# A change to a kernel

A Trainium2 kernel in Tile. Each change is traced through the code before it is run; then its result is given, and at the end why.

## The inputs

From the reference program:

~~~python
kernel_name = 'mk_adj_preln_d4_adj_256_0ea14e'
~~~

The reference program's inputs, by name, type and shape:

~~~text
x: float32 [64, 256, 256]
adj: int32 [64, 256, 256]
L0_gnn_Wq: float32 [256, 256]
L0_gnn_Wk: float32 [256, 256]
L0_gnn_Wv: float32 [256, 256]
L0_gnn_Wo: float32 [256, 256]
L0_gnn_bo: float32 [256]
L1_gnn_W: float32 [256, 256]
L1_gnn_a: float32 [512, 1]
L2_gnn_weight: float32 [3, 256, 256]
L2_gnn_w_ih: float32 [768, 256]
L2_gnn_w_hh: float32 [768, 256]
L2_gnn_b_ih: float32 [768]
L2_gnn_b_hh: float32 [768]
L3_gnn_W: float32 [256, 256]
L3_gnn_b: float32 [256]
L3_gnn_a: float32 [4, 128]
~~~

## The kernel

This version passes the check below.

~~~python
import math
from contextlib import ExitStack
import concourse.bass as bass
import concourse.tile as tile
from concourse import mybir
from concourse.masks import make_identity
from concourse._compat import with_exitstack
FP = mybir.dt.float32
I32 = mybir.dt.int32
AF = mybir.ActivationFunctionType
ALU = mybir.AluOpType
AX = mybir.AxisListType
P = 128
EPS = 1e-5
BIG = 3.0e38
FILL0 = -1.0e9
FILL = -9.0e15
ALPHA = 0.2
@with_exitstack
def tile_adj_preln_d4(
    ctx: ExitStack,
    tc: tile.TileContext,
    x: bass.AP,
    adj: bass.AP,
    wq: bass.AP,
    wk: bass.AP,
    wv: bass.AP,
    wo: bass.AP,
    bo: bass.AP,
    w1: bass.AP,
    a1: bass.AP,
    ggw: bass.AP,
    w_ih: bass.AP,
    w_hh: bass.AP,
    b_ih: bass.AP,
    b_hh: bass.AP,
    w3: bass.AP,
    b3: bass.AP,
    a3: bass.AP,
    out: bass.AP,
):
    nc = tc.nc
    B, N, D = x.shape
    NL = ggw.shape[0]
    H0, H3 = 8, a3.shape[0]
    D0, C3 = D // H0, D // H3
    assert N == 2 * P and D == 2 * P and B % 2 == 0 and H0 == 8 and H3 == 4
    T = 4
    N2 = 2 * N
    SCALE = 1.0 / math.sqrt(D0)
    const = ctx.enter_context(tc.tile_pool(name="const", bufs=1))
    io = ctx.enter_context(tc.tile_pool(name="io", bufs=4))
    psum = ctx.enter_context(tc.tile_pool(name="psum", bufs=4, space=bass.MemoryType.PSUM))
    def bank2(name):
        return psum.tile([P, 2, 512], FP, tag="ps", name=name)
    def flat(ap):
        return ap.rearrange("p a b -> p (a b)")
    mm = nc.tensor.matmul
    def loads(p):
        xt = io.tile([P, T, D], FP, tag="x", name=f"x_{p}")
        at = io.tile([P, T, N], I32, tag="adj", name=f"adj_{p}")
        nc.sync.dma_start(xt, x[2 * p : 2 * p + 2].rearrange("g (c p) d -> p (g c) d", p=P))
        nc.sync.dma_start(at, adj[2 * p : 2 * p + 2].rearrange("g (c p) d -> p (g c) d", p=P))
        return xt, at
    loaded = {0: loads(0)}
    ident = const.tile([P, P], FP, name="ident")
    make_identity(nc, ident)
    mhalf = const.tile([P, T], FP, name="mhalf")
    nc.vector.memset(mhalf, -0.5)
    def load_w(name, w):
        t = const.tile([P, w.shape[0] // P, w.shape[1]], FP, name=name)
        nc.sync.dma_start(t, w.rearrange("(k p) o -> p k o", p=P))
        return t
    wq_sb = load_w("wq_sb", wq)
    wk_sb = load_w("wk_sb", wk)
    wv_sb = load_w("wv_sb", wv)
    wo_sb = load_w("wo_sb", wo)
    gg_sb = const.tile([P, NL, 2, D], FP, name="gg_sb")
    for l in range(NL):
        nc.sync.dma_start(gg_sb[:, l], ggw[l].rearrange("(k p) o -> p k o", p=P))
    def row_bcast(dst, vec):
        n = vec.shape[0]
        nc.sync.dma_start(
            dst, bass.AP(tensor=vec.tensor, offset=vec.offset, ap=[[0, P], [1, n]])
        )
    bo_bc = const.tile([P, D], FP, name="bo_bc")
    row_bcast(bo_bc, bo)
    w1a = const.tile([P, 2, D + 1], FP, name="w1a")
    nc.sync.dma_start(w1a[:, :, 0:D], w1.rearrange("(k p) o -> p k o", p=P))
    wa1_bc = const.tile([P, 2, P], FP, name="wa1_bc")
    w3a = const.tile([P, 2, D + H3], FP, name="w3a")
    wdst_bc = const.tile([P, 2, H3, P], FP, name="wdst_bc")
    b3a_bc = const.tile([P, D + H3], FP, name="b3a_bc")
    row_bcast(b3a_bc[:, 0:D], b3)
    wihT = const.tile([P, 2, 3 * D], FP, name="wihT")
    whhT = const.tile([P, 2, 3 * D], FP, name="whhT")
    brz = const.tile([P, 4], FP, name="brz")
    bih_sb = const.tile([P, 6], FP, name="bih_sb")
    bhh_sb = const.tile([P, 6], FP, name="bhh_sb")
    nc.sync.dma_start(bih_sb, b_ih.rearrange("(k p) -> p k", p=P))
    nc.sync.dma_start(bhh_sb, b_hh.rearrange("(k p) -> p k", p=P))
    with tc.tile_pool(name="prep", bufs=1) as prep:
        def transposed(dst, src, rows):
            n = rows // P
            for k in range(2):
                for o in range(0, n, 4):
                    m = min(4, n - o)
                    ps = bank2(f"tw_{k}_{o}")
                    for i in range(m):
                        nc.tensor.transpose(
                            ps[:, 0, i * P : (i + 1) * P],
                            src[:, o + i, k * P : (k + 1) * P],
                            ident,
                        )
                    nc.vector.tensor_copy(dst[:, k, o * P : (o + m) * P], ps[:, 0, 0 : m * P])
        for w, wT, nm in ((w_ih, wihT, "wih_sb"), (w_hh, whhT, "whh_sb")):
            t = prep.tile([P, 6, D], FP, tag="wg", bufs=2, name=nm)
            nc.sync.dma_start(t, w.rearrange("(k p) d -> p k d", p=P))
            transposed(wT, t, 3 * D)
        nc.vector.tensor_add(brz, bih_sb[:, 0:4], bhh_sb[:, 0:4])
        nc.vector.tensor_scalar_mul(brz, brz, 0.5)
        w1T = prep.tile([P, 2, D], FP, name="w1T")
        transposed(w1T, w1a, D)
        a1_sb = prep.tile([P, 2, 2], FP, name="a1_sb")
        nc.sync.dma_start(a1_sb.rearrange("p w k -> p (w k)"), a1.rearrange("(c p) e -> p (c e)", p=P))
        for f in range(2):
            ps = bank2(f"wa_{f}")
            for k in range(2):
                mm(ps[:, 0, 0:2], w1T[:, k, f * P : (f + 1) * P], a1_sb[:, :, k], start=k == 0, stop=k == 1)
            wa = prep.tile([P, 2], FP, tag="wa", bufs=2, name=f"wa_sb_{f}")
            nc.vector.tensor_copy(wa, ps[:, 0, 0:2])
            nc.vector.tensor_copy(wa1_bc[:, f, :], wa[:, 0:1].to_broadcast([P, P]))
            nc.vector.tensor_copy(w1a[:, f, D : D + 1], wa[:, 1:2])
        w3_sb = prep.tile([P, 2, D], FP, name="w3_sb")
        nc.sync.dma_start(w3_sb, w3.rearrange("(k p) o -> p k o", p=P))
        transposed(w3a, w3_sb, D)
        blk = prep.tile([P, 2, 2, H3], FP, name="blk")
        nc.vector.memset(blk, 0.0)
        for h in range(H3):
            r0 = (h * C3) % P
            for w in range(2):
                nc.sync.dma_start(
                    blk[r0 : r0 + C3, h * C3 // P, w, h : h + 1],
                    a3[h : h + 1, w * C3 : (w + 1) * C3].rearrange("o c -> c o"),
                )
        for f in range(2):
            ps = bank2(f"w3s_{f}")
            for k in range(2):
                mm(
                    ps[:, 0, 0 : 2 * H3],
                    w3_sb[:, k, f * P : (f + 1) * P],
                    blk[:, k].rearrange("p w h -> p (w h)"),
                    start=k == 0,
                    stop=k == 1,
                )
            nc.vector.tensor_copy(w3a[:, f, D : D + H3], ps[:, 0, 0:H3])
            ws = prep.tile([P, H3], FP, tag="ws", bufs=2, name=f"ws_{f}")
            nc.vector.tensor_copy(ws, ps[:, 0, H3 : 2 * H3])
            nc.vector.tensor_copy(wdst_bc[:, f], ws.unsqueeze(2).to_broadcast([P, H3, P]))
        b3_sb = prep.tile([P, 2], FP, name="b3_sb")
        nc.sync.dma_start(b3_sb, b3.rearrange("(k p) -> p k", p=P))
        b3_w = prep.tile([P, 2, P], FP, name="b3_w")
        nc.vector.tensor_copy(b3_w, b3_sb.unsqueeze(2).to_broadcast([P, 2, P]))
        blk_s = prep.tile([P, 2, H3], FP, name="blk_s")
        nc.vector.tensor_add(blk_s, blk[:, :, 0, :], blk[:, :, 1, :])
        ps = bank2("b3s")
        for k in range(2):
            mm(ps[:, 0, 0:H3], b3_w[:, k, :], blk_s[:, k, :], start=k == 0, stop=k == 1)
        nc.vector.tensor_copy(b3a_bc[:, D : D + H3], ps[:, 0, 0:H3])
    work = ctx.enter_context(tc.tile_pool(name="work", bufs=2))
    small = ctx.enter_context(tc.tile_pool(name="small", bufs=4))
    def w4(name):
        return work.tile([P, T, D], FP, tag="w4", bufs=17, name=name)
    def w4T(name):
        return w4(name).rearrange("p (a b) d -> p a (b d)", a=2)
    def w8(name):
        return work.tile([P, H0, N], FP, tag="w8", bufs=4, name=name)
    def mask(name):
        return work.tile([P, T, N], FP, tag="mask", bufs=2, name=name)
    def norm_relu_T(xt, nm):
        st = small.tile([P, T, 6], FP, tag="st", name=f"st_{nm}")
        mv = small.tile([P, T, 2], FP, tag="mv", name=f"mv_{nm}")
        for t in range(T):
            nc.vector.bn_stats(st[:, t, :], xt[:, t, :])
        for t in range(T):
            nc.vector.bn_aggr(mv[:, t, :], st[:, t, :])
        rs = small.tile([P, T], FP, tag="rs", name=f"rs_{nm}")
        nc.gpsimd.tensor_scalar_add(rs, mv[:, :, 1], EPS)
        nc.gpsimd.tensor_tensor(rs, rs, mhalf, ALU.pow)
        xn = w4(f"xn_{nm}")
        for t in range(T):
            nc.vector.tensor_scalar(
                xn[:, t, :], xt[:, t, :], mv[:, t, 0:1], rs[:, t : t + 1], ALU.subtract, ALU.mult
            )
        yield
        ps = bank2(f"psn_{nm}")
        for k in range(2):
            for t in range(T):
                nc.tensor.transpose(ps[:, k, t * P : (t + 1) * P], xn[:, t, k * P : (k + 1) * P], ident)
        hT = work.tile([P, 2, N2], FP, tag="hT", bufs=4, name=f"hT_{nm}")
        nc.scalar.activation(hT, ps, AF.Relu)
        return hT
    def token_mm(rhs, hT, ps4):
        for t in range(T):
            for k in range(2):
                mm(ps4[t], hT[:, k, t * P : (t + 1) * P], rhs[:, k, :], start=k == 0, stop=k == 1)
    def token_ps(name):
        ps = bank2(name)
        v = ps.rearrange("p a (b d) -> p (a b) d", d=D)
        return v, [v[:, t, :] for t in range(T)]
    def exp_rows(e, n, zs, nm):
        mx = small.tile([P, n], FP, tag=f"mx{n}", name=f"mx_{nm}")
        nc.vector.tensor_reduce(mx, e, AX.X, ALU.max, negate=True)
        for i in range(n):
            nc.scalar.activation(
                e[:, i, :], e[:, i, :], AF.Exp, bias=mx[:, i : i + 1], accum_out=zs[:, i : i + 1]
            )
    def layer0(xt, at, p):
        mb0 = mask(f"mb0_{p}")
        nc.vector.tensor_scalar(mb0, at, 0.0, BIG, ALU.is_gt, ALU.mult)
        nc.gpsimd.tensor_scalar_add(mb0, mb0, FILL0)
        hT = yield from norm_relu_T(xt, f"0_{p}")
        nc.gpsimd.tensor_add(xt, xt, bo_bc.unsqueeze(1).to_broadcast([P, T, D]))
        yield
        qk = []
        for w, nm in ((wq_sb, "q"), (wk_sb, "k")):
            ps = bank2(f"ps{nm}_{p}")
            for o in range(2):
                for k in range(2):
                    mm(ps[:, o, :], w[:, k, o * P : (o + 1) * P], hT[:, k, :], start=k == 0, stop=k == 1)
            t = w4T(f"{nm}T_{p}")
            nc.scalar.copy(t, ps)
            qk.append(t)
        qT, kT = qk
        psv, psv4 = token_ps(f"psv_{p}")
        token_mm(wv_sb, hT, psv4)
        v = w4(f"v_{p}")
        nc.vector.tensor_copy(v, psv)
        yield
        ctxs = w4(f"ctxs_{p}")
        def scores(t):
            g = t // 2
            s = w8(f"s_{p}_{t}")
            for half in range(2):
                ps = bank2(f"pss_{p}_{t}_{half}")
                for cc in range(2):
                    for j in range(2):
                        r = (2 * half + j) * D0
                        mm(
                            ps[:, j, cc * N : (cc + 1) * N],
                            qT[r : r + D0, cc, t * P : (t + 1) * P],
                            kT[r : r + D0, cc, g * N : (g + 1) * N],
                            start=True,
                            stop=True,
                        )
                nc.vector.scalar_tensor_tensor(
                    s[:, 4 * half : 4 * half + 4, :],
                    ps.rearrange("p a (b d) -> p (a b) d", d=N),
                    SCALE,
                    mb0[:, t : t + 1, :].to_broadcast([P, 4, N]),
                    ALU.mult,
                    ALU.min,
                )
            zs = small.tile([P, H0], FP, tag="zs8", name=f"zs0_{p}_{t}")
            exp_rows(s, H0, zs, f"0_{p}_{t}")
            return s, zs
        def attend(t, s, zs):
            g = t // 2
            pT = w8(f"pT_{p}_{t}").rearrange("p h (c d) -> p h c d", c=2)
            for half in range(2):
                ps = bank2(f"pst_{p}_{t}_{half}")
                psr = ps.rearrange("p a (b d) -> p (a b) d", d=P)
                for i in range(4):
                    for c in range(2):
                        nc.tensor.transpose(
                            psr[:, 2 * i + c, :], s[:, 4 * half + i, c * P : (c + 1) * P], ident
                        )
                dst = pT[:, 4 * half : 4 * half + 4].rearrange("p h c d -> p (h c d)")
                if half:
                    nc.scalar.copy(dst, flat(ps))
                else:
                    nc.vector.tensor_copy(dst, flat(ps))
            rz = small.tile([P, H0], FP, tag="rz8", name=f"rz0_{p}_{t}")
            nc.vector.reciprocal(rz, zs)
            ps = bank2(f"psc_{p}_{t}")
            for i in range(H0):
                h = 4 * (i % 2) + i // 2
                for c in range(2):
                    mm(
                        ps[:, 0, h * D0 : (h + 1) * D0],
                        pT[:, i, c, :],
                        v[:, 2 * g + c, h * D0 : (h + 1) * D0],
                        start=c == 0,
                        stop=c == 1,
                    )
            nc.vector.tensor_tensor(
                ctxs[:, t, :].rearrange("p (c h d) -> p c h d", c=2, d=D0),
                ps[:, 0, 0:D].rearrange("p (c h d) -> p c h d", c=2, d=D0),
                rz.rearrange("p (h c) -> p c h", c=2).unsqueeze(3).to_broadcast([P, 2, 4, D0]),
                ALU.mult,
            )
        before = None
        for t in range(T):
            now = (t, *scores(t))
            yield
            if before is not None:
                attend(*before)
                yield
            before = now
        attend(*before)
        yield
        ps = bank2(f"psct_{p}")
        for k in range(2):
            for t in range(T):
                nc.tensor.transpose(ps[:, k, t * P : (t + 1) * P], ctxs[:, t, k * P : (k + 1) * P], ident)
        cT = w4T(f"cT_{p}")
        nc.scalar.copy(cT, ps)
        yield
        pso, pso4 = token_ps(f"pso_{p}")
        token_mm(wo_sb, cT, pso4)
        nc.vector.tensor_add(xt, pso, xt)
        yield
    def layer1(xt, at, p):
        m1 = w4(f"m1_{p}")
        nc.vector.tensor_scalar(m1, at, 0.0, None, ALU.is_gt)
        yield
        ps, ps4 = token_ps(f"psm_{p}")
        for g in range(2):
            for cj in range(2):
                for ci in range(2):
                    nc.tensor.transpose(
                        ps4[2 * g + cj][:, ci * P : (ci + 1) * P],
                        m1[:, 2 * g + ci, cj * P : (cj + 1) * P],
                        ident,
                    )
        mb1 = mask(f"mb1_{p}")
        nc.vector.tensor_scalar(mb1, ps, BIG, FILL, ALU.mult, ALU.add)
        hT = yield from norm_relu_T(xt, f"1_{p}")
        yield
        psf = bank2(f"psf_{p}")
        for k in range(2):
            mm(psf[:, 0, :], wa1_bc[:, k, :], hT[:, k, :], start=k == 0, stop=k == 1)
        wh = w4(f"wh_{p}")
        f2 = small.tile([P, T], FP, tag="f2", name=f"f2_{p}")
        for g in range(2):
            ps = bank2(f"psw_{p}_{g}")
            for c in range(2):
                t = 2 * g + c
                for k in range(2):
                    mm(ps[:, c, 0 : D + 1], hT[:, k, t * P : (t + 1) * P], w1a[:, k, :], start=k == 0, stop=k == 1)
            nc.vector.tensor_copy(f2[:, 2 * g : 2 * g + 2].unsqueeze(2), ps[:, :, D : D + 1])
            nc.scalar.copy(wh[:, 2 * g : 2 * g + 2, :], ps[:, :, 0:D])
        e = w4(f"e1_{p}")
        for g in range(2):
            nc.vector.tensor_tensor(
                e[:, 2 * g : 2 * g + 2, :],
                psf[:, 0:1, g * N : (g + 1) * N].to_broadcast([P, 2, N]),
                f2[:, 2 * g : 2 * g + 2].unsqueeze(2).to_broadcast([P, 2, N]),
                ALU.add,
            )
        nc.vector.scalar_tensor_tensor(e, e, ALPHA, e, ALU.mult, ALU.max)
        nc.vector.tensor_tensor(e, e, mb1, ALU.min)
        zs = small.tile([P, T], FP, tag="zs4", name=f"zs1_{p}")
        exp_rows(e, T, zs, f"1_{p}")
        rz = small.tile([P, T], FP, tag="rz4", name=f"rz1_{p}")
        nc.vector.reciprocal(rz, zs)
        nc.vector.tensor_tensor(wh, wh, rz.unsqueeze(2).to_broadcast([P, T, D]), ALU.mult)
        yield
        ps, ps4 = token_ps(f"psh_{p}")
        for t in range(T):
            g, ci = divmod(t, 2)
            for cj in range(2):
                mm(
                    ps4[t],
                    e[:, 2 * g + cj, ci * P : (ci + 1) * P],
                    wh[:, 2 * g + cj, :],
                    start=cj == 0,
                    stop=cj == 1,
                )
        ex = w4(f"ex_{p}")
        nc.vector.tensor_scalar_min(ex, ps, 0.0)
        nc.scalar.activation(ex, ex, AF.Exp)
        nc.vector.scalar_tensor_tensor(ex, ex, -1.0, xt, ALU.add, ALU.add)
        nc.vector.scalar_tensor_tensor(xt, ps, 0.0, ex, ALU.max, ALU.add)
        yield
    def layer2(xt, at, p):
        am = mask(f"am_{p}")
        nc.vector.tensor_scalar(am, at, 0.0, None, ALU.not_equal)
        hT = yield from norm_relu_T(xt, f"2_{p}")
        yield
        for l in range(NL):
            nm = f"{p}_{l}"
            psm, psm4 = token_ps(f"psgm_{nm}")
            token_mm(gg_sb[:, l], hT, psm4)
            m = w4(f"m_{nm}")
            nc.scalar.copy(m, psm)
            yield
            psa = bank2(f"psa_{nm}")
            for o in range(2):
                for g in range(2):
                    for c in range(2):
                        mm(
                            psa[:, o, g * N : (g + 1) * N],
                            m[:, 2 * g + c, o * P : (o + 1) * P],
                            am[:, 2 * g + c, :],
                            start=c == 0,
                            stop=c == 1,
                        )
            aT = w4T(f"aT_{nm}")
            nc.scalar.copy(aT, psa)
            yield
            def gate(terms, o0, name):
                ps = bank2(f"{name}_{nm}")
                for o in range(2):
                    c0 = (o0 + o) * P
                    n = 0
                    for w, src in terms:
                        for k in range(2):
                            mm(
                                ps[:, o, :],
                                w[:, k, c0 : c0 + P],
                                src[:, k, :],
                                start=n == 0,
                                stop=n == 2 * len(terms) - 1,
                            )
                            n += 1
                return ps
            both = ((whhT, hT), (wihT, aT))
            def sigmoid(o0, name):
                ps = gate(both, o0, f"ps{name}")
                s = w4T(f"{name}_{nm}")
                for o in range(2):
                    nc.scalar.activation(
                        s[:, o, :], ps[:, o, :], AF.Tanh, bias=brz[:, o0 + o : o0 + o + 1], scale=0.5
                    )
                nc.vector.tensor_scalar(s, s, 0.5, 0.5, ALU.mult, ALU.add)
                return s
            r = sigmoid(0, "r")
            pshn = gate(((whhT, hT),), 4, "pshn")
            hn = w4T(f"hn_{nm}")
            for o in range(2):
                nc.vector.scalar_tensor_tensor(
                    hn[:, o, :], pshn[:, o, :], bhh_sb[:, 4 + o : 5 + o], r[:, o, :], ALU.add, ALU.mult
                )
            psin = gate(((wihT, aT),), 4, "psin")
            nc.vector.tensor_add(hn, psin, hn)
            for o in range(2):
                nc.scalar.activation(hn[:, o, :], hn[:, o, :], AF.Tanh, bias=bih_sb[:, 4 + o : 5 + o])
            yield
            z = sigmoid(2, "z")
            hnew = work.tile([P, 2, N2], FP, tag="hT", bufs=4, name=f"hg_{nm}")
            nc.gpsimd.tensor_sub(hnew, hT, hn)
            nc.vector.tensor_mul(hnew, hnew, z)
            nc.vector.tensor_add(hnew, hnew, hn)
            hT = hnew
            yield
        ps, ps4 = token_ps(f"psx_{p}")
        for t in range(T):
            for k in range(2):
                nc.tensor.transpose(ps4[t][:, k * P : (k + 1) * P], hT[:, k, t * P : (t + 1) * P], ident)
        nc.vector.tensor_add(xt, ps, xt)
        yield
    def layer3(xt, at, p):
        mb3 = mask(f"mb3_{p}")
        nc.vector.tensor_scalar(mb3, at, 1.0, BIG, ALU.is_equal, ALU.mult)
        nc.gpsimd.tensor_scalar_add(mb3, mb3, FILL)
        hT = yield from norm_relu_T(xt, f"3_{p}")
        yield
        f = work.tile([P, T, D + H3], FP, tag="f3", bufs=1, name=f"f3_{p}")
        for g in range(2):
            ps = bank2(f"psf3_{p}_{g}")
            for c in range(2):
                t = 2 * g + c
                for k in range(2):
                    mm(ps[:, c, 0 : D + H3], hT[:, k, t * P : (t + 1) * P], w3a[:, k, :], start=k == 0, stop=k == 1)
            nc.vector.tensor_tensor(
                f[:, 2 * g : 2 * g + 2, :],
                ps[:, :, 0 : D + H3],
                b3a_bc.unsqueeze(1).to_broadcast([P, 2, D + H3]),
                ALU.add,
            )
        sd = w8(f"sd_{p}").rearrange("p (h g) d -> p h (g d)", h=H3)
        for half in range(2):
            ps = bank2(f"pssd_{p}_{half}")
            for j in range(2):
                for k in range(2):
                    mm(ps[:, j, :], wdst_bc[:, k, 2 * half + j, :], hT[:, k, :], start=k == 0, stop=k == 1)
            nc.scalar.copy(sd[:, 2 * half : 2 * half + 2, :], ps)
        yield
        def scores(t):
            g = t // 2
            e = w4(f"e3_{p}_{t}")
            nc.vector.tensor_tensor(
                e,
                sd[:, :, g * N : (g + 1) * N],
                f[:, t, D : D + H3].unsqueeze(2).to_broadcast([P, H3, N]),
                ALU.add,
            )
            nc.vector.scalar_tensor_tensor(e, e, ALPHA, e, ALU.mult, ALU.max)
            nc.vector.tensor_tensor(e, e, mb3[:, t : t + 1, :].to_broadcast([P, H3, N]), ALU.min)
            zs = small.tile([P, H3], FP, tag="zs4", name=f"zs3_{p}_{t}")
            exp_rows(e, H3, zs, f"3_{p}_{t}")
            return e, zs
        def attend(t, e, zs):
            g = t // 2
            ps = bank2(f"pst3_{p}_{t}")
            psr = ps.rearrange("p a (b d) -> p (a b) d", d=P)
            for h in range(H3):
                for c in range(2):
                    nc.tensor.transpose(psr[:, 2 * h + c, :], e[:, h, c * P : (c + 1) * P], ident)
            eT = w4(f"eT_{p}_{t}").rearrange("p h (c d) -> p (h c) d", c=2)
            nc.scalar.copy(eT, psr)
            rz = small.tile([P, H3], FP, tag="rz4", name=f"rz3_{p}_{t}")
            nc.vector.reciprocal(rz, zs)
            pso = bank2(f"pso3_{p}_{t}")
            for h in range(H3):
                for c in range(2):
                    mm(
                        pso[:, 0, h * C3 : (h + 1) * C3],
                        eT[:, 2 * h + c, :],
                        f[:, 2 * g + c, h * C3 : (h + 1) * C3],
                        start=c == 0,
                        stop=c == 1,
                    )
            o = small.tile([P, D], FP, tag="o3", bufs=2, name=f"o3_{p}_{t}")
            nc.vector.tensor_tensor(
                o.rearrange("p (h d) -> p h d", d=C3),
                pso[:, 0, 0:D].rearrange("p (h d) -> p h d", d=C3),
                rz.unsqueeze(2).to_broadcast([P, H3, C3]),
                ALU.mult,
            )
            nc.gpsimd.tensor_add(xt[:, t, :], o, xt[:, t, :])
        before = None
        for t in range(T):
            now = (t, *scores(t))
            yield
            if before is not None:
                attend(*before)
                yield
            before = now
        attend(*before)
        nc.sync.dma_start(out[2 * p : 2 * p + 2].rearrange("g (c p) d -> p (g c) d", p=P), xt)
        yield
    def pair(p):
        xt, at = loaded.pop(p)
        if p + 1 < B // 2:
            loaded[p + 1] = loads(p + 1)
        for layer in (layer0, layer1, layer2, layer3):
            yield from layer(xt, at, p)
    LEAD, UNDER_WAY = 7, 3
    active, p = [], 0
    while active or p < B // 2:
        if p < B // 2 and (not active or (len(active) < UNDER_WAY and active[-1][1] >= LEAD)):
            active.append([pair(p), 0])
            p += 1
        for item in list(active):
            try:
                next(item[0])
                item[1] += 1
            except StopIteration:
                active.remove(item)
_INS = [
    "x", "adj", "L0_gnn_Wq", "L0_gnn_Wk", "L0_gnn_Wv", "L0_gnn_Wo", "L0_gnn_bo", "L1_gnn_W", "L1_gnn_a",
    "L2_gnn_weight", "L2_gnn_w_ih", "L2_gnn_w_hh", "L2_gnn_b_ih", "L2_gnn_b_hh",
    "L3_gnn_W", "L3_gnn_b", "L3_gnn_a",
]
def kernel(**inputs):
    import numpy as _np
    import concourse.bacc as _bacc
    import concourse.tile as _tile
    from concourse import mybir as _mybir
    from concourse.bass_utils import run_bass_kernel_spmd as _run
    nc = _bacc.Bacc("TRN2", target_bir_lowering=False, num_devices=1)
    arrays, args = {}, []
    for name in _INS:
        a = _np.ascontiguousarray(inputs[name])
        arrays[f"in_{name}_dram"] = a
        args.append(
            nc.dram_tensor(f"in_{name}_dram", a.shape, _mybir.dt.from_np(a.dtype), kind="ExternalInput").ap()
        )
    shape = arrays["in_x_dram"].shape
    args.append(nc.dram_tensor("out_0_dram", shape, FP, kind="ExternalOutput").ap())
    with _tile.TileContext(nc) as tc:
        tile_adj_preln_d4(tc, *args)
    r = _run(nc, [arrays], core_ids=[0])
    return r.results[0]["out_0_dram"]
~~~

## The check

Each version is built for the chip and then run in the instruction-level simulator with its race detector on. The run must end, and the outputs must be finite and agree with the reference within bounds. A version can fail by a data race, a semaphore race, a deadlock, NaN or inf, wrong values, a read of memory that it has not written, or a refusal by the build. The simulator fills memory that was never written with NaN and refuses most reads of bytes that still belong to an earlier tile. Tile gives a tile its slot at its first write; tiles of one tag take their slots in the order in which the code first writes them, while other ready work may be reordered; a deadlock over slots is found when the kernel is built.

## Change 1, to the kernel above

~~~diff
--- before.py
+++ after.py
@@ -170,11 +170,11 @@
     work = ctx.enter_context(tc.tile_pool(name="work", bufs=2))
     small = ctx.enter_context(tc.tile_pool(name="small", bufs=4))
     def w4(name):
-        return work.tile([P, T, D], FP, tag="w4", bufs=17, name=name)
+        return work.tile([P, T, D], FP, tag="w4", bufs=16, name=name)
     def w4T(name):
         return w4(name).rearrange("p (a b) d -> p a (b d)", a=2)
     def w8(name):
-        return work.tile([P, H0, N], FP, tag="w8", bufs=4, name=name)
+        return work.tile([P, H0, N], FP, tag="w8", bufs=2, name=name)
     def mask(name):
         return work.tile([P, T, N], FP, tag="mask", bufs=2, name=name)
     def norm_relu_T(xt, nm):
@@ -237,25 +237,25 @@
         v = w4(f"v_{p}")
         nc.vector.tensor_copy(v, psv)
         yield
-        ctxs = w4(f"ctxs_{p}")
+        cT = w4T(f"cT_{p}")
         def scores(t):
             g = t // 2
             s = w8(f"s_{p}_{t}")
+            pss = [bank2(f"pss_{p}_{t}_{half}") for half in range(2)]
+            for cc in range(2):
+                for hh in range(4):
+                    r = hh * D0
+                    mm(
+                        pss[hh // 2][:, hh % 2, cc * N : (cc + 1) * N],
+                        qT[r : r + D0, cc, t * P : (t + 1) * P],
+                        kT[r : r + D0, cc, g * N : (g + 1) * N],
+                        start=True,
+                        stop=True,
+                    )
             for half in range(2):
-                ps = bank2(f"pss_{p}_{t}_{half}")
-                for cc in range(2):
-                    for j in range(2):
-                        r = (2 * half + j) * D0
-                        mm(
-                            ps[:, j, cc * N : (cc + 1) * N],
-                            qT[r : r + D0, cc, t * P : (t + 1) * P],
-                            kT[r : r + D0, cc, g * N : (g + 1) * N],
-                            start=True,
-                            stop=True,
-                        )
                 nc.vector.scalar_tensor_tensor(
                     s[:, 4 * half : 4 * half + 4, :],
-                    ps.rearrange("p a (b d) -> p (a b) d", d=N),
+                    pss[half].rearrange("p a (b d) -> p (a b) d", d=N),
                     SCALE,
                     mb0[:, t : t + 1, :].to_broadcast([P, 4, N]),
                     ALU.mult,
@@ -264,9 +264,8 @@
             zs = small.tile([P, H0], FP, tag="zs8", name=f"zs0_{p}_{t}")
             exp_rows(s, H0, zs, f"0_{p}_{t}")
             return s, zs
-        def attend(t, s, zs):
-            g = t // 2
-            pT = w8(f"pT_{p}_{t}").rearrange("p h (c d) -> p h c d", c=2)
+        def turn(t, s, zs, pT):
+            i0 = (t % 2) * P
             for half in range(2):
                 ps = bank2(f"pst_{p}_{t}_{half}")
                 psr = ps.rearrange("p a (b d) -> p (a b) d", d=P)
@@ -275,47 +274,59 @@
                         nc.tensor.transpose(
                             psr[:, 2 * i + c, :], s[:, 4 * half + i, c * P : (c + 1) * P], ident
                         )
-                dst = pT[:, 4 * half : 4 * half + 4].rearrange("p h c d -> p (h c d)")
+                dst = pT[:, 8 * half : 8 * half + 8, i0 : i0 + P]
                 if half:
-                    nc.scalar.copy(dst, flat(ps))
+                    nc.scalar.copy(dst, psr)
                 else:
-                    nc.vector.tensor_copy(dst, flat(ps))
+                    nc.vector.tensor_copy(dst, psr)
             rz = small.tile([P, H0], FP, tag="rz8", name=f"rz0_{p}_{t}")
             nc.vector.reciprocal(rz, zs)
-            ps = bank2(f"psc_{p}_{t}")
-            for i in range(H0):
-                h = 4 * (i % 2) + i // 2
+            rzw = small.tile([P, 2, 4, D0], FP, tag="rzw", bufs=3, name=f"rzw_{p}_{t}")
+            nc.vector.tensor_copy(
+                rzw, rz.rearrange("p (h c) -> p c h", c=2).unsqueeze(3).to_broadcast([P, 2, 4, D0])
+            )
+            return rzw
+        def attend(g, pT, rzs):
+            ps = bank2(f"psc_{p}_{g}")
+            for cc in range(2):
                 for c in range(2):
-                    mm(
-                        ps[:, 0, h * D0 : (h + 1) * D0],
-                        pT[:, i, c, :],
-                        v[:, 2 * g + c, h * D0 : (h + 1) * D0],
-                        start=c == 0,
-                        stop=c == 1,
+                    for hh in range(4):
+                        h = 4 * cc + hh
+                        mm(
+                            ps[hh * D0 : (hh + 1) * D0, 0, cc * N : (cc + 1) * N],
+                            v[:, 2 * g + c, h * D0 : (h + 1) * D0],
+                            pT[:, 2 * (2 * hh + cc) + c, :],
+                            start=c == 0,
+                            stop=c == 1,
+                        )
+            for ti, rzw in enumerate(rzs):
+                for cc in range(2):
+                    nc.tensor.transpose(
+                        ps[:, 1, cc * N + ti * P : cc * N + (ti + 1) * P],
+                        rzw[:, cc].rearrange("p h d -> p (h d)"),
+                        ident,
                     )
+            rzT = small.tile([P, 2 * N], FP, tag="rzT", bufs=2, name=f"rzT_{p}_{g}")
+            nc.scalar.copy(rzT, ps[:, 1, :])
             nc.vector.tensor_tensor(
-                ctxs[:, t, :].rearrange("p (c h d) -> p c h d", c=2, d=D0),
-                ps[:, 0, 0:D].rearrange("p (c h d) -> p c h d", c=2, d=D0),
-                rz.rearrange("p (h c) -> p c h", c=2).unsqueeze(3).to_broadcast([P, 2, 4, D0]),
+                cT[:, :, g * N : (g + 1) * N],
+                ps[:, 0, :].rearrange("p (c i) -> p c i", c=2),
+                rzT.rearrange("p (c i) -> p c i", c=2),
                 ALU.mult,
             )
-        before = None
-        for t in range(T):
-            now = (t, *scores(t))
-            yield
-            if before is not None:
-                attend(*before)
+        pT, rzs, before = None, [], None
+        for t in range(T + 1):
+            if t < T:
+                now = (t, *scores(t))
+                yield
+            if t > 0:
+                if t % 2 == 1:
+                    pT, rzs = work.tile([P, 2 * H0, N], FP, tag="pT", bufs=1, name=f"pT_{p}_{t}"), []
+                rzs.append(turn(*before, pT))
+                if t % 2 == 0:
+                    attend((t - 1) // 2, pT, rzs)
                 yield
             before = now
-        attend(*before)
-        yield
-        ps = bank2(f"psct_{p}")
-        for k in range(2):
-            for t in range(T):
-                nc.tensor.transpose(ps[:, k, t * P : (t + 1) * P], ctxs[:, t, k * P : (k + 1) * P], ident)
-        cT = w4T(f"cT_{p}")
-        nc.scalar.copy(cT, ps)
-        yield
         pso, pso4 = token_ps(f"pso_{p}")
         token_mm(wo_sb, cT, pso4)
         nc.vector.tensor_add(xt, pso, xt)
~~~

### Trace

1. Hunks in order.
   - `w4` goes from 17 to 16 slots and `w8` from 4 to 2.
   - `ctxs` gives way to `cT` (tag `w4`), now made before the loop.
   - `scores` opens both `pss` tiles first and runs heads `hh` 0..3 across their four banks.
   - `turn` copies transposes into a two-query-block `pT` and builds `rzw` (tag `rzw`, 3 slots).
   - `attend(g, ...)` writes context already transposed into bank 0 of `psc` and transposed `rzw` into bank 1, then `rzT` (2 slots), then `cT`.
   - The loop runs `T + 1` trips, with tag `pT` at 1 slot. The `psct` transposes are gone.

2. Scores, banks. Do different row tiles meet in one bank? D0 = 32, so `r` is 0, 32, 64, 96. `pss[hh // 2][:, hh % 2, ...]` gives hh=0 tile 0 bank 0, hh=1 tile 0 bank 1, hh=2 tile 1 bank 0, hh=3 tile 1 bank 1. Each row tile owns a bank, and cc=0 and cc=1 of one hh share a row tile and use columns 0..255 and 256..511. The Trainium skill's PSUM page names different row tiles in one bank as the hazard, and that does not arise. `start=True` at cc=1 clears bits, not data, and nothing accumulates afterwards.

3. Score index. In `pss[half]`, (a b) is 2j+cc, so s index = 4·half+2j+cc = 2hh+cc, holding head 4cc+hh. All eight rows are written before `exp_rows`.

4. `turn`, indices. `psr[:, 2 * i + c, :]` goes to `pT[:, 8 * half + 2i + c, i0 : i0 + P]`, so the pT row is 2·(s index)+c. `attend` reads `pT[:, 2 * (2 * hh + cc) + c, :]`, the same row. For t=0, i0=0; t=1, i0=128; t=2, i0=0; t=3, i0=128. All 256 columns are written before `attend`. Source and destination are both [128, 8, 128].

5. Loop trips.
   - t=0: scores only.
   - t=1: scores(1), pT opened, turn(0).
   - t=2: scores(2), turn(1), attend(0), with (2-1)//2 = 0.
   - t=3: scores(3), a fresh pT and list, turn(2).
   - t=4: no scores, `before` is still t=3's tuple, turn(3), attend(1).

   Each `rzs` has two entries.

6. `attend`, matmuls. Stationary [128, 32] from `v`, moving [128, 256], output 32 partitions at 0/32/64/96 by 256 columns. Do the open groups of four heads clear one another's bits? With c outside hh, four groups are open in one bank, but each lies in its own quadrant. Per quadrant the order is cc=0 c=0, c=1, then cc=1 c=0, c=1, so a group closes before the next start there. The PSUM page says `first_mm` clears the bank on written quadrants only and that different quadrants are independent. Column tiles may share a bank on disjoint partitions.

7. Layout of the result. Partition hh·32+d at cc is feature cc·128+hh·32+d = (4cc+hh)·32+d, which is head h at d. Columns are tokens g·256+i. `cT[:, :, g * N : (g + 1) * N]` is [128, 2, 256], matching what `token_mm(wo_sb, cT, pso4)` expects. g=0 and g=1 fill the whole tile.

8. The reciprocal. `rz` index 2hh+cc splits as (h c), so `rzw[:, cc, hh, d]` is 1/z for head 4cc+hh. Its transpose puts tokens on the free axis at cc·256+ti·128. Four transposes fill all 512 columns of bank 1 before `scalar.copy(rzT, ps[:, 1, :])`. Bank 0 is a separate bank, so these starts cannot disturb the sums. The final multiply has one PSUM input and one SBUF input, which is legal.

9. Slots of `pT`, `rzw`, `rzT`. Can pairs interleave and starve one slot? Layer 0 has 12 steps; pT is opened at steps 6 and 10 and last read at steps 8 and 11. The next pair starts at the predecessor's step 8, so its step 6 meets step 13. There is no interleaving. Two `rzw` are live, with three slots.

10. Slots of `w8`. Two `s` tiles are live alone: s_2 takes s_0's slot after turn(0). Can `sd` make three? `sd` is opened at step 23+4·NL and last read at 29+4·NL. For the pair 14 steps behind that is its steps 9+4·NL onward, past step 11 if NL ≥ 1. A fourth pair starts one round after the first ends, at round 33+4·NL, so its `s` steps 4..11 fall in rounds 36..43 (+4·NL), while the third pair's `sd` spans rounds 37..43. So three are wanted at once.

11. Is that a cycle? s_1 waits for turn(0) to free s_0. turn(0) needs s_0, its `pT`, and PSUM tiles. `pss_1`'s two tiles may sit in two of four PSUM slots, leaving two that circulate; `pst` halves and layer 3's `pst3`, `pso3` are opened and drained without needing s_1. turn(0) does not read anything of s_1, and `sd`'s readers do not depend on `s`. Ready work can be issued past the blocked write, so the slot frees. s_2 behind turn(1) and attend(0) has the same shape. A delay, not a loop.

12. `w4` at 16. Layer 0 peaks at q, k, v, cT, as before with ctxs; cT gets its slot at the first `attend`. Other layers hold about four each, so three pairs fit in 16.

13. Space, in bytes per partition. Change: -4096 - 16384 + 16384 + 3072 + 4096 = +3072. Const about 32.4K + 2048·NL, io 32768, work 127040, small about 10752: about 202950 + 2048·NL against about 212,800. It fits for NL up to 4, and `L2_gnn_weight` is [3, 256, 256], so NL is 3.

14. Weighing. Indices, banks and groups agree. The remaining risks are the column-tiled output at partition 96 and two-slot `w8` beside `sd`. The riskiest new access is the four open groups in `psc` bank 0, closed by `ps[hh * D0 : (hh + 1) * D0, 0, ...]` placing each in its own quadrant. The forecast is a pass.

Verdict before the run: it passes the check (chance of passing: 80 in 100).

### Result

The version deadlocked.

~~~text
DeadlockException: Deadlock detected!
Tile x_5_2897 (needed by I-2899, InstDMACopy from kernel.py::62) is waiting for a slot of tag 'x' of pool 'io' (bufs=4); all of that tag's slots are held by x_1_228, x_2_436, x_3_793, x_4_2476.
Tile adj_7_5036 (needed by I-5038, InstDMACopy from kernel.py::63) is waiting for a slot of tag 'adj' of pool 'io' (bufs=4); all of that tag's slots are held by adj_3_794, adj_4_2477, adj_5_2898, adj_6_3353.
Tile f3_2_2677 (needed by I-2683, InstTensorTensor from kernel.py::487) is waiting for a slot of tag 'f3' of pool 'work' (bufs=1); all of that tag's slots are held by f3_1_2309.
Tile mb0_4_2901 (needed by I-2902, InstTensorScalarPtr from kernel.py::220) is waiting for a slot of tag 'mask' of pool 'work' (bufs=2); all of that tag's slots are held by mb0_3_2480, mb3_2_2559.
Tile s_3_1_2703 (needed by I-2714, InstTensorScalarPtr from kernel.py::256) is waiting for a slot of tag 'w8' of pool 'work' (bufs=2); all of that tag's slots are held by s_3_0_2628, sd_2_2690.
Tile pst3_1_3_2727 (needed by I-2728, InstMatmult from kernel.py::521) is waiting for a slot of tag 'ps' of pool 'psum' (bufs=4); all of that tag's slots are held by psf3_2_0_2678, psf3_2_1_2684, pss_3_1_0_2704, pss_3_1_1_2705.
If the tiles on a line above must be live at the same time, raise bufs= for their tag or give some of them another tag.
  line 594, in kernel: with _tile.TileContext(nc) as tc:
~~~

## Trying a fix

All four `ps` slots are held by tiles that cannot drain. `psf3_2_0` and `psf3_2_1` wait to write `f3_2`, whose single slot `f3_1` holds until pair 1's last `attend`; that needs `pst3_1_3`, which waits for `ps`. `pss_3_1_0` and `pss_3_1_1` wait to write `s_3_1`: `s_3_0` and `sd_2` hold both `w8` slots, and `turn(0)`, which would free `s_3_0`, needs `ps` behind `pst3_1_3`. `w8` at `bufs=2` set this off; step 11 missed the `f3` block. One of the two blocks must go. A third `w8` slot costs 8192 bytes per partition, a second `f3` slot 4160. `rzT` needs one slot and `rzw` two, which gives back 3072.

~~~diff
--- before.py
+++ after.py
@@ -282,5 +282,5 @@
             rz = small.tile([P, H0], FP, tag="rz8", name=f"rz0_{p}_{t}")
             nc.vector.reciprocal(rz, zs)
-            rzw = small.tile([P, 2, 4, D0], FP, tag="rzw", bufs=3, name=f"rzw_{p}_{t}")
+            rzw = small.tile([P, 2, 4, D0], FP, tag="rzw", bufs=2, name=f"rzw_{p}_{t}")
             nc.vector.tensor_copy(
                 rzw, rz.rearrange("p (h c) -> p c h", c=2).unsqueeze(3).to_broadcast([P, 2, 4, D0])
@@ -307,5 +307,5 @@
                         ident,
                     )
-            rzT = small.tile([P, 2 * N], FP, tag="rzT", bufs=2, name=f"rzT_{p}_{g}")
+            rzT = small.tile([P, 2 * N], FP, tag="rzT", bufs=1, name=f"rzT_{p}_{g}")
             nc.scalar.copy(rzT, ps[:, 1, :])
             nc.vector.tensor_tensor(
@@ -478,5 +478,5 @@
         hT = yield from norm_relu_T(xt, f"3_{p}")
         yield
-        f = work.tile([P, T, D + H3], FP, tag="f3", bufs=1, name=f"f3_{p}")
+        f = work.tile([P, T, D + H3], FP, tag="f3", bufs=2, name=f"f3_{p}")
         for g in range(2):
             ps = bank2(f"psf3_{p}_{g}")
~~~

With two `f3` slots, `psf3_2` drains beside `f3_1`. The two `pss_3_1` tiles may still wait, but two `ps` slots circulate through `pst3_1_3`, `pso3_1_3` and `pst_3_0`, so `turn(0)` frees `s_3_0`. Later `s` tiles wait the same way. The two `rzw` tiles of one query group are read before the next group needs their slots. Space grows by 1088 bytes, to about 204100 + 2048·NL against about 212,800. The main risk is another slot cycle in `mask` or `w8`. Chance of passing: 77 in 100.

The patched version passed the check.

The run confirms that with a second `f3` slot the build orders every instruction and the outputs agree; the patched version was not run on a chip. The patch cures the fault for the check and keeps `w8` at two slots. It gives up 1088 bytes per partition and the spare `rzw` and `rzT` slots. The run did not test those two cuts alone, nor whether the space required them.

## Why change 1 failed

The rule comes from the check's description: a tile takes its slot at its first write, and tiles of one tag are first written in code order. A PSUM tile whose drain waits for another tag therefore keeps its slot, and later `ps` tiles cannot overtake those before them. `sd_2` could not leave either: pair 2's `scores` read `f[:, t, D : D + H3]`, so they wait on the same `f3` chain. Before the change, `bufs=4` on `w8` left a slot for `s_3_1`, so its score tiles drained and two `ps` slots went on circulating.

On a chip. The build stops while the instructions are being ordered, so no program exists and nothing reaches a chip.

The trace in hindsight. Step 11 went wrong. Step 10 had correctly counted three `w8` tiles wanted at once. Step 11 then dismissed it with "leaving two that circulate" and "`sd`'s readers do not depend on `s`", without asking who held the other two `ps` slots. Pair 2 trails pair 1 by seven steps, so its `psf3` tiles are written one round before pair 1's final `attend(*before)`.

`sd`'s readers also read `f`, so they do depend on that chain, and through PSUM on `s_3_1`. "Ready work can be issued past the blocked write" overlooked the order of first writes within the `ps` tag. Step 14 named two-slot `w8` beside `sd` as a risk, yet its forecast of a pass rested on step 11 and was wrong. As the patched version shows, two `w8` slots do not deadlock the build once `f3` has a second slot.

To carry over. When a tag's `bufs` is cut and the tiles wanted at once exceed it, list which PSUM tiles wait to be drained into that tag and into every other tag whose slots may all be held. If together they fill the PSUM tag, follow whether each holder's release needs a later PSUM tile.
